# A change to a kernel

A Trainium2 kernel in raw Bass. Each change is traced through the code before it is run; then its result is given, and at the end why.

## The inputs

From the reference program:

~~~python
kernel_name = 'mk_gps_d1_gnn_r16_c44b5e'
~~~

The reference program's inputs, by name, type and shape:

~~~text
x: float32 [3125, 512]
src: int32 [53125]
dst: int32 [53125]
L0_gnn_Wq: float32 [2, 512, 512]
L0_gnn_bq: float32 [2, 512]
L0_gnn_Wk: float32 [2, 512, 512]
L0_gnn_Wv: float32 [2, 512, 512]
L0_gnn_Wo: float32 [2, 512, 512]
L0_gnn_bo: float32 [2, 512]
L0_gnn_W1: float32 [2, 128, 512]
L0_gnn_b1: float32 [2, 128]
L0_gnn_W2: float32 [2, 512, 128]
L0_gnn_b2: float32 [2, 512]
L0_gnn_g1: float32 [2, 512]
L0_gnn_beta1: float32 [2, 512]
L0_gnn_g2: float32 [2, 512]
L0_gnn_beta2: float32 [2, 512]
L0_gnn_ln_g: float32 [512]
L0_gnn_ln_b: float32 [512]
L0_mix_Wq: float32 [512, 512]
L0_mix_bq: float32 [512]
L0_mix_Wk: float32 [512, 512]
L0_mix_bk: float32 [512]
L0_mix_Wv: float32 [512, 512]
L0_mix_bv: float32 [512]
L0_mix_Wp: float32 [512, 512]
L0_mix_bp: float32 [512]
L0_ffn_Wg: float32 [512, 8]
L0_ffn_bg: float32 [8]
L0_ffn_W1: float32 [8, 512, 128]
L0_ffn_b1: float32 [8, 128]
L0_ffn_W2: float32 [8, 128, 512]
L0_ffn_b2: float32 [8, 512]
~~~

## The kernel

This version passes the check below. Parts that the changes do not touch are left out, as marked.

~~~python
from contextlib import ExitStack
import concourse.bass as bass
from concourse import mybir
P = 128
N, D, H, DH = 3125, 512, 8, 64
NT = 25
ROWS = [min(P, N - P * t) for t in range(NT)]
CHUNKS = [(c, min(512, N - c)) for c in range(0, N, 512)]
NCK = len(CHUNKS)
NE = 53125
ET = 416
EP = ET * P
# ... lines 13 to 18 left out
TB, TP = 4, 104
# ... lines 20 to 23 left out
CAP = 16
# ... lines 25 to 41 left out
NODE_TILES = [list(range(4 * c, min(4 * c + 4, NT))) for c in range(NCK)]
# ... lines 43 to 45 left out
    def up(self, by=1):
        self.n += by
        return self.sem, by
    def now(self):
        return self.sem, self.n
def uses(n, ring, slot):
    return len(range(slot, n, ring))
# ... lines 53 to 58 left out
def build(nc, A, out):
    with ExitStack() as ctx:
        pe, dve, act, pool, sp = nc.tensor, nc.vector, nc.scalar, nc.gpsimd, nc.sync
        def sb(name, shape, dt=F32):
            return ctx.enter_context(nc.sbuf_tensor(name, shape, dt))
        def sem(name):
# ... lines 65 to 70 stand in the diff
            stageR = under.enter_context(nc.sbuf_tensor("stageR", [P, 4, 512], F32R))
        stage = sb("stage", [P, 4, 512])
        work = sb("work", [P, 3, 512])
        rowsb = sb("rowsb", [P, 4, 512])
        ordE = sb("ordE", [P, ET])
        fvE = sb("fvE", [P, ET, 2])
# ... lines 77 to 85 left out
        qblk1 = sb("qblk1", [P, 4, 8, 32])
# ... lines 87 to 95 left out
        st = sb("st", [P, 4 * 7 * 6])
        mv = sb("mv", [P, NT, 2])
        rs = sb("rs", [P, NT])
        small = sb("small", [P, 64])
        same16, outside = small[:, 32:48], small[:, 48:64]
        blockc = st[:, 0:8].rearrange("p (x q) -> p x q", x=2)
        seg_t = st[:, 8:24].rearrange("p (k c) -> p k c", k=2)
        seg_f, rec4 = st[:, 24:26], st[:, 28:32]
        st4 = st[:, :].rearrange("p (f c s) -> p f c s", f=4, c=7)
        snB = mt[:, 0:ET]
        area = ctx.enter_context(ExitStack())
        def tensor(name, shape, dt=F32):
            return area.enter_context(nc.sbuf_tensor(name, shape, dt))
        with ExitStack() as under:
            under.enter_context(nc.sbuf_tensor("under_m0", [P, 3, 4, 512], F32))
            Mraw = under.enter_context(nc.sbuf_tensor("Mraw", [P, 3, 4, 512], F32))
            Mh = under.enter_context(nc.sbuf_tensor("Mh", [P, 3, 4, 512], F32R))
        with ExitStack() as under:
            under.enter_context(nc.sbuf_tensor("under_m1", [P, 3, 4, 512], F32))
            Ml = under.enter_context(nc.sbuf_tensor("Ml", [P, 3, 4, 512], F32R))
# ... lines 116 to 119 left out
        PS = [ctx.enter_context(nc.psum_tensor(f"ps{i}", [P, 512], F32)) for i in range(8)]
        KVd = [dram(f"KVd{l}", [N, 2 * D]) for l in range(2)]
        Qd = [dram(f"Qd{l}", [N, D]) for l in range(2)]
        aggd = [dram(f"aggd{l}", [AGG_ROWS, D]) for l in range(2)]
        mixd = dram("mixd", [N, D])
        nfd = dram("nfd", [ET, P])
        fixd = dram("fixd", [2, H, SEQ])
        step_v = Tally(sem("dve_step"))
        step_a = Tally(sem("act_step"))
        const_made = sem("const_made")
        filled = sem("filled")
# ... lines 131 to 135 left out
        w_hi, w_lo = sem("w_hi"), sem("w_lo")
# ... lines 137 to 141 left out
        x_hi, x_lo = sem("x_hi"), sem("x_lo")
        qkv_mm, q_out, kv_out = sem("qkv_mm"), sem("q_out"), sem("kv_out")
        st_out = [sem(f"st_out{i}") for i in range(4)]
        def fill_program():
            dve.memset(zero, 0.0).then_inc(filled, 1)
            dve.memset(Y0[:, 512 * (NT - 1):512 * NT - 256], 0.0).then_inc(filled, 1)
            dve.memset(Y0[:, 512 * NT - 256:512 * NT], 0.0).then_inc(filled, 1)
# ... lines 149 to 159 left out
        def first_loads():
# ... lines 161 to 164 left out
            sp.wait_ge(filled, 3)
# ... lines 166 to 176 left out
            for n in range(12):
                w, k = n // 4, n % 4
                if n >= 4:
                    sp.wait_ge(w_lo, n - 3)
# ... lines 181 to 193 left out
        def norm_x_dve(g):
            tiles = GROUPS[g]
            a, b = tiles[0], tiles[-1] + 1
            if g == 4:
                dve.wait_ge(filled, 3)
            dve.wait_ge(x_in[g], 32 if g == 4 else 16)
            for t in tiles:
                dve.bn_stats(out=st[:, 6 * t:6 * t + 6], in_=Yt0[:, t, :]).then_inc(ln_stat, 1)
            dve.wait_ge(ln_stat, b)
            for t in tiles:
                dve.bn_aggr(out=mv[:, t, :], in_=st[:, 6 * t:6 * t + 6]).then_inc(*step_v.up())
            dve.wait_ge(*step_v.now())
            dve.tensor_scalar(rs[:, a:b], mv[:, a:b, 1], EPS, None, ALU.add).then_inc(ln_var, 1)
            dve.wait_ge(ln_std, g + 1)
            dve.reciprocal(rs[:, a:b], rs[:, a:b]).then_inc(*step_v.up())
            dve.wait_ge(*step_v.now())
            for t in tiles:
                dve.tensor_scalar(Yt0[:, t, :], Yt0[:, t, :], mv[:, t, 0:1], rs[:, t:t + 1],
                                  ALU.subtract, ALU.mult).then_inc(xn_made, 1)
        def low_weights():
            for n in range(12):
                dve.wait_ge(w_hi, n + 1)
                dve.tensor_tensor(Wl0[:, n // 4, n % 4, :], stage[:, n % 4, :],
                                  Wh0[:, n // 4, n % 4, :].bitcast(F32), ALU.subtract).then_inc(w_lo, 1)
        def spread_act(g):
            a, b = GROUPS[g][0], GROUPS[g][-1] + 1
            act.wait_ge(ln_var, g + 1)
            act.activation(rs[:, a:b], rs[:, a:b], ACT.Sqrt).then_inc(ln_std, 1)
        def columns_act(t):
            r = ROWS[t]
            act.wait_ge(xt_turned, t + 1)
            act.activation(xT[:, :, P * t:P * t + r], k4(PS[4 + t % 2][:, :])[:, :, 0:r], ACT.Copy
                           ).then_inc(xt_made, 1)
        def high_weights():
            for n in range(12):
                act.wait_ge(w_in[n % 4], 16 * (n // 4 + 1))
                act.activation(Wh0[:, n // 4, n % 4, :], stage[:, n % 4, :], ACT.Copy).then_inc(w_hi, 1)
# ... lines 231 to 249 left out
        def index_dve():
            def done():
                dve.wait_ge(*step_v.now())
# ... lines 253 to 276 left out
            dve.scalar_tensor_tensor(out=toL, in0=iotaT[:, :], scalar=float(ET), in1=nodeL,
                                     op0=ALU.add, op1=ALU.subtract).then_inc(*step_v.up())
# ... lines 279 to 414 left out
        QKV_E = 3 * NT
        TURN0 = (0, 3 * NT)
        def qkv_dve(l, xs, beside):
            dve.wait_ge(row_in, ROW_Q[l])
            dve.tensor_scalar(rowsb[:, 0, :], rowsb[:, 0, :], 0.125, None, ALU.mult).then_inc(*step_v.up())
            def low(u):
                t = u % NT
                r = ROWS[t]
                dve.wait_ge(x_hi, TURN0[l] + u + 1)
                dve.tensor_tensor(xs[:, u % 2, 1, :, 0:r], xT[:, :, P * t:P * t + r],
                                  xs[:, u % 2, 0, :, 0:r].bitcast(F32), ALU.subtract).then_inc(x_lo, 1)
# ... lines 426 to 438 left out
        def qkv_act(l, xs, x_ready, head, tail):
            def high(u):
                t = u % NT
                r = ROWS[t]
                if u < NT:
                    x_ready(t)
                if u >= 2:
                    act.wait_ge(qkv_mm, QKV_E * l + products_of(u - 2))
                act.activation(xs[:, u % 2, 0, :, 0:r], xT[:, :, P * t:P * t + r], ACT.Copy).then_inc(x_hi, 1)
# ... lines 448 to 463 left out
        def qkv_pe(l, xs, Wh, Wl, beside):
            pe.wait_ge(w_lo, (12, 40)[l])
            for u in range(2 * NT):
                r = ROWS[u % NT]
                pe.wait_ge(x_lo, TURN0[l] + u + 1)
                for w in ((1, 2) if u < NT else (0,)):
# ... lines 470 to 475 left out
                    for k in range(4):
# ... lines 477 to 479 left out
                        mm = pe.matmul(PS[e % 4][0:r, :], xl, Wh[:, w, k, :], start=False, stop=(k == 3))
                    mm.then_inc(qkv_mm, 1)
                beside(u)
        def qkv_sp(l, beside):
            for e in range(QKV_E):
# ... lines 485 to 493 left out
                sp.dma_start(table[P * t:P * t + r, :], stage[0:r, e % 4, :]).then_inc(st_out[e % 4], 16)
        def kv_stored(e, l):
            for i in range(4):
                e.wait_ge(st_out[i], 16 * (l * uses(QKV_E, 4, i) + uses(2 * NT, 4, i)))
        def tables_stored(e, l):
            for i in range(4):
                e.wait_ge(st_out[i], 16 * (l + 1) * uses(QKV_E, 4, i))
        kb = [mt[:, 512 * i:512 * (i + 1)] for i in range(2)]
        vb = [h8(mt[:, 1024 + 520 * i:1024 + 520 * (i + 1)]) for i in range(2)]
        BD = k4(mt[:, 2064:2584])
        qs = [rowsb[:, 0, :], Y0[:, 12288:12800]]
        mixq = dram("mixq", [N, D])
# ... lines 506 to 512 left out
        def branch_pe():
            def context(t):
# ... lines 515 to 517 left out
                for h in range(H):
                    a, c = 64 * (h % 2), 65 * (h // 2)
                    mm = pe.matmul(PS[6][a:a + 64, c:c + 65], kb[u][0:r, DH * h:DH * (h + 1)], vb[u][0:r, h, :],
                                   start=(t == 0 and h < 2), stop=(t == NT - 1 and h >= 6), skip_group_check=True)
                mm.then_inc(m_ctx, 1)
            pe.wait_ge(w_lo, 24)
            for t in range(NT):
                r = ROWS[t]
                pe.wait_ge(x_lo, 2 * NT + t + 1)
                for w in range(3):
                    e = 3 * t + w
                    bank = PS[(QKV_E + e) % 4]
# ... lines 530 to 533 left out
                    for k in range(4):
# ... lines 535 to 537 left out
                        mm = pe.matmul(bank[0:r, :], xl, Mh[:, w, k, :], start=False, stop=(k == 3))
                    mm.then_inc(m_p, 1)
# ... lines 540 to 542 left out
        def branch_act():
            def high(t):
                r = ROWS[t]
                if t < 2:
                    act.wait_ge(qkv_mm, QKV_E - 1 + t)
                else:
                    act.wait_ge(m_p, 3 * (t - 1))
                act.activation(xs0[:, t % 2, 0, :, 0:r], xT[:, :, P * t:P * t + r], ACT.Copy).then_inc(x_hi, 1)
            high(0)
            high(1)
            for t in range(NT):
# ... lines 554 to 556 left out
                for h in range(H):
                    last = act.activation(b[:, DH * h:DH * (h + 1)], b[:, DH * h:DH * (h + 1)], ACT.Exp,
                                          bias=small[0:r, 8 + h:9 + h], accum_out=small[0:r, 16 + h:17 + h])
                last.then_inc(m_exp, 1)
                if t + 2 < NT:
                    high(t + 2)
                act.wait_ge(m_neg, 2 * t + 2)
                act.activation(q, q, ACT.Exp).then_inc(m_exp, 1)
        def branch_dve():
            def bank_of(e):
                dve.wait_ge(m_p, e + 1)
                return PS[(QKV_E + e) % 4]
            def low(t):
                r = ROWS[t]
                dve.wait_ge(x_hi, 2 * NT + t + 1)
                dve.tensor_tensor(xs0[:, t % 2, 1, :, 0:r], xT[:, :, P * t:P * t + r],
                                  xs0[:, t % 2, 0, :, 0:r].bitcast(F32), ALU.subtract).then_inc(x_lo, 1)
# ... lines 574 to 596 left out
            def query(t):
# ... lines 598 to 606 left out
                dve.tensor_tensor(h8(q), h8(q), s.unsqueeze(2).to_broadcast([r, H, DH]), ALU.subtract).then_inc(m_neg, 1)
# ... lines 608 to 616 left out
            low(0)
            dve.wait_ge(tab_turned, TURNED)
            dve.wait_ge(nf_out, 16)
            for i in range(2):
                dve.memset(vb[i][:, :, DH], 1.0).then_inc(filled, 1)
            dve.memset(BD, 0.0).then_inc(filled, 1)
            dve.wait_ge(row_in, 16 * 4)
            for t in range(NT):
                if t + 1 < NT:
                    low(t + 1)
# ... lines 627 to 629 left out
                if t == 0:
                    dve.wait_ge(filled, 6)
# ... lines 632 to 636 left out
            for i in range(2):
# ... lines 638 to 640 left out
                last = dve.tensor_copy(BD[a:a + 64, :, P + i:P + i + 1], acc[:, :, DH:DH + 1])
            last.then_inc(m_bd, 1)
# ... lines 643 to 664 left out
        for rest in (index_of_pe, index_of_act, index_of_dve):
            for _ in rest:
                pass
        qkv_sp(0, head_sp)
        branch_sp()
        branch_pe()
        branch_act()
        branch_dve()
        area.close()
# ... lines 674 to 679 stand in the diff
                under.enter_context(nc.sbuf_tensor(f"under_agg{l}", [P, 12800], F32))
                hi = [under.enter_context(nc.sbuf_tensor(f"aggH{l}_{i}", [P, 4, 512], F32R)) for i in range(2)]
                under.enter_context(nc.sbuf_tensor(f"under_row{l}", [P, 4, 512], F32))
                lo = under.enter_context(nc.sbuf_tensor(f"aggL{l}", [P, 4, 512], F32R))
            return hi, [lo, stageR]
        bgr = WA[:, 0].rearrange("p k o -> p (k o)")[:, 1200:1208]
        router = WA[:, 0].rearrange("p k o -> p (k o)")[:, 0:1200].rearrange("p (s e) -> p s e", s=6)
        aggH, aggL = agg_tensors(0)
        Y, G = tensor("Y1", [P, 12800]), tensor("G1", [P, 16, 512])
        def pair(G, i):
            return G[:, i:i + 2, :].rearrange("p a b -> p (a b)")
        def edge_views(Y, G, l):
            kvs = [Y[:, 1024 * i:1024 * (i + 1)] for i in range(12)]
            kT = [work[:, i, :] for i in range(3)]
            pT = [stage[:, 2, :]]
            spare = [WA[:, w, 2 * i:2 * i + 2, :].rearrange("p a b -> p (a b)") for w in range(3) for i in range(2)]
# ... lines 696 to 703 left out
            qblk = [pair(G, 8).rearrange("p (k b s) -> p k b s", k=4, b=8), qblk1[:, :, :, :]]
            onehot = [Y[:, 12288 + P * i:12288 + P * (i + 1)] for i in range(2)]
            return kvs, probs, qblk, onehot, kT, pT
        def join_views(Y, G):
            part = [G[0:TP, 4 * i:4 * i + 4, :] for i in range(2)]
            wide = [Y[0:H, 1024 * i:1024 * i + SEQ + 1] for i in range(5)]
            fixm, fixl = (Y[0:H, 5120 + 1024 * i:5120 + 1024 * i + SEQ].rearrange("p (t k) -> p t k", k=2)
                          for i in range(2))
            lastm, smin_l, ssum_l = (Y[:, 7168 + ET * i:7168 + ET * (i + 1)] for i in range(3))
            return part, wide, fixm, fixl, lastm, smin_l, ssum_l
        def crowd_views(Y):
            at = [9216]
            def take(p, n):
                ap = Y[0:p, at[0]:at[0] + n]
                at[0] += n
                return ap
            wide = [take(HC, P + 1) for _ in range(2)] + [take(HC, P) for _ in range(4)]
            return wide, take(P, HC), take(P, HC), take(P, P), [
                take(HC, 2 * NJ).rearrange("p (j k) -> p j k", k=2) for _ in range(2)]
        kvs, probs, qblk, onehot, kT, pT = edge_views(Y, G, 0)
        TURN_BANKS, SC, AG = [PS[2:5], PS[0:5]], [PS[5], PS[6]], PS[7]
# ... lines 725 to 733 left out
        g_in = sem("g_in")
# ... lines 735 to 737 left out
        def out_views(G):
            return k4(G[:, 10, :]), k4(G[:, 11, :]), G[:, 15, :], mt[:, 1536:2048], rowsb[:, 0, :], WA[:, 2]
# ... lines 740 to 743 left out
        def out_sp(views):
            qT, oT, qb, ob, outb, Wp = views
            sp.wait_ge(qkv_mm, QKV_E)
            sp.dma_start(Wp, kpo(A["MpT"])).then_inc(g_in, 16)
# ... lines 748 to 750 left out
            for i in range(2):
                sp.wait_ge(mq_st[i], 16 * uses(NT, 2, i))
# ... lines 753 to 762 left out
        def out_pe(views):
# ... lines 764 to 770 left out
            pe.wait_ge(g_in, 16)
            pe.wait_ge(m_bd, 1)
            for s in range(OUT * NT):
# ... lines 774 to 780 left out
                if k == 3:
# ... lines 782 to 787 left out
                    for f in range(4):
                        mm = pe.matmul(PS[1][0:r, 2 * f:2 * f + 2], qT[:, f, 0:r], BD[:, f, P:P + 2], start=(f == 0),
                                       stop=(f == 3), skip_group_check=True)
                    mm.then_inc(m_c, 1)
# ... lines 792 to 794 left out
                if k >= 10 and k < 14:
                    if k == 10:
                        pe.wait_ge(m_oe, t + 1)
                    mm = pe.matmul(PS[1][0:r, :], oT[:, k - 10, 0:r], Wp[:, k - 10, :], start=(k == 10), stop=(k == 13))
                    if k == 13:
                        mm.then_inc(m_b, 1)
# ... lines 801 to 825 left out
        def out_act(views):
            qT, oT, qb, ob, outb, Wp = views
            yield
            for s in range(OUT * NT):
                t, k = divmod(s, OUT)
                r = ROWS[t]
                if k == 1:
# ... lines 833 to 835 left out
                    act.activation(qT[:, :, 0:r], k4(PS[0][:, :])[:, :, 0:r], ACT.Copy).then_inc(m_qe, 1)
                if k == 8:
# ... lines 838 to 840 left out
                    act.activation(oT[:, :, 0:r], k4(PS[1][:, :])[:, :, 0:r], ACT.Copy).then_inc(m_oe, 1)
# ... lines 842 to 846 left out
        def turn_table(l):
# ... lines 848 to 859 left out
            for e, (kind, n) in enumerate(order):
# ... lines 861 to 882 left out
        def attend_pool(l, begin):
            KV = KVN[l]
            kv_stored(pool, l)
            if l == 0:
                pool.wait_ge(qkv_mm, QKV_E)
            else:
                pool.wait_ge(w2_mm, WO)
# ... lines 890 to 937 left out
        def attend_pe(l, side):
# ... lines 939 to 947 left out
            def turn_hot(j):
                pe.wait_ge(hot, NJ * l + j + 1)
                bank = bank_of("hot", j)
                mm = pe.transpose(bank[:, 0:P], onehot[j % 2], ident[:, :])
                if l == 0:
                    mm = pe.matmul(bank[:, P:P + 16], onehot[j % 2],
# ... lines 954 to 956 left out
            def turn_q(j):
                pe.wait_ge(q_in, 16 * (NJ * l + j + 1))
                bank = bank_of("q", j)
                for k in range(4):
                    mm = pe.transpose(bank[:, k * P:(k + 1) * P], qslot[:, k * P:(k + 1) * P], ident[:, :])
                mm.then_inc(turned, 1)
            def turn_k(n):
# ... lines 964 to 966 left out
                for k in range(4):
                    mm = pe.transpose(bank[:, k * P:(k + 1) * P], kvs[a][:, k * P:(k + 1) * P], ident[:, :])
                mm.then_inc(turned, 1)
            def turn_p(g):
                pe.wait_ge(normed, NQ * l + g + 1)
                bank = bank_of("p", g)
                for i in range(4):
                    mm = pe.transpose(bank[:, i * P:(i + 1) * P], pT[g % len(pT)][:, i * P:(i + 1) * P], ident[:, :])
                mm.then_inc(turned, 1)
            def score(n):
# ... lines 977 to 987 left out
                for k in range(4):
                    mm = pe.matmul(bank[32 * k:32 * k + 32, at], qblk[j % 2][:, k, 2 * (c % 4) + c // 4, :],
                                   kT[n % len(kT)][:, k * P:(k + 1) * P], start=False, stop=True, skip_group_check=True)
                mm.then_inc(sc, 1)
            def gather(g):
# ... lines 993 to 996 left out
                for h in range(H):
                    for i in range(4):
                        a = (4 * g + i) % KVN[l]
                        mm = pe.matmul(AG[32 * i:32 * i + 32, DH * h:DH * (h + 1)], probs[x][:, i, h, :],
# ... lines 1001 to 1028 left out
        def attend_dve(l, side, begin, work_free):
            def done():
                dve.wait_ge(*step_v.now())
# ... lines 1032 to 1092 left out
            for i in range(2):
                dve.memset(qblk[i], 0.0)
                last = dve.memset(probs[i], 0.0)
# ... lines 1096 to 1119 left out
        def attend_act(l, side, begin, work_free):
# ... lines 1121 to 1128 left out
            def empty_q(j):
# ... lines 1130 to 1133 left out
                for y in range(2):
                    r = slice(64 * y, 64 * y + 64)
                    last = act.activation(qblk[j % 2][r, :, :, CAP * y:CAP * (y + 1)],
                                          bank[r, :].rearrange("p (k b s) -> p k b s", k=4, b=8), ACT.Copy, scale=-1.0)
                last.then_inc(out_a, 1)
            def exps_of(g):
# ... lines 1140 to 1142 left out
                for i in range(4):
                    t = 4 * g + i
                    last = act.activation(pT[g % len(pT)][:, P * i:P * (i + 1)], SC[g % 2][:, P * i:P * (i + 1)], ACT.Exp,
# ... lines 1146 to 1176 left out
        def crowded(l):
# ... lines 1178 to 1322 left out
            def crowd_act():
                begin(act)
                for j in range(NJ):
# ... lines 1326 to 1338 left out
                    for c in range(NCH):
# ... lines 1340 to 1344 left out
                        for h in range(H):
                            last = act.activation(stage[:, 0, DH * h:DH * (h + 1)], PS[4][:, DH * h:DH * (h + 1)],
# ... lines 1347 to 1417 left out
        def setup_pe():
            for b in range(TB):
                last = pe.transpose(PS[4][0:1, b * TP:(b + 1) * TP], start[:, b:b + 1], ident[0:TP, 0:TP])
# ... lines 1421 to 1425 left out
            def done():
                dve.wait_ge(*step_v.now())
# ... lines 1428 to 1484 left out
        def join_pe(l):
            if l == 0:
                setup_pe()
            for kind in range(2):
                pe.wait_ge(*next_of(jd_seen))
                src = wide[kind][:, 0:SEQ].rearrange("p (t k) -> p t k", k=2)
                for i in range(8):
                    k, b = divmod(i, TB)
                    mm = pe.transpose(PS[4][0:TP, 64 * kind + i * H:64 * kind + i * H + H],
                                      src[:, b * TP:(b + 1) * TP, k], ident[0:H, 0:H])
            mm.then_inc(*jp_made.up())
            for i in range(8):
                k, b = divmod(i, TB)
                pe.wait_ge(sel, 8 * l + i + 1)
                for q in range(TB):
                    mm = pe.matmul(PS[q][0:TP, :], work[0:TP, i % 3, q * TP:(q + 1) * TP], part[k][:, b, :],
# ... lines 1501 to 1523 left out
        w1_mm, relu, w2_mm, ff_add = sem("w1_mm"), sem("relu"), sem("w2_mm"), sem("ff_add")
        WO = 4 * NCK
# ... lines 1526 to 1549 left out
        def is_normal(e, stage_no, c):
            e.wait_ge(nrm, NCK * stage_no + c + 1)
            e.wait_ge(nrm_a, NCK * stage_no + c + 1)
        def finish_pe(l):
            pe.wait_ge(wa_in, WA_IN[l])
            pe.wait_ge(w_lo, WO_CUT[l] + 4)
            def turn_row(t):
                r, bank, row = ROWS[t], PS[4 + t % 2], G[:, 8 + t % 4, :]
                pe.wait_ge(ag_in[t % 4], 16 * (l * uses(NT, 4, t % 4) + t // 4 + 1))
# ... lines 1559 to 1565 left out
            for c, (c0, cn) in enumerate(CHUNKS):
                hi, lo = aggH[c % 2], aggL[c % 2]
                cw = cn + cn % 2
                pe.wait_ge(ag_lo, NT * l + NODE_TILES[c][-1] + 1)
                for f in range(4):
                    if c:
                        pe.wait_ge(wo_add, WO * l + 4 * (c - 1) + f + 1)
                    else:
                        pe.wait_ge(join_ev, TB * l + f + 1)
                    for k in range(4):
                        wh, wl = WoH[:, k, f * P:(f + 1) * P], WoL[:, k, f * P:(f + 1) * P]
                        pe.matmul(PS[f][:, 0:cw], wl, hi[:, k, 0:cw], start=(k == 0), stop=False)
                        pe.matmul(PS[f][:, 0:cw], wh, hi[:, k, 0:cw], start=False, stop=False)
                        mm = pe.matmul(PS[f][:, 0:cw], wh, lo[:, k, 0:cw], start=False, stop=(k == 3))
                    mm.then_inc(wo_mm, 1)
                    if c + 1 < NCK and f < len(NODE_TILES[c + 1]):
                        turn_row(NODE_TILES[c + 1][f])
            for c, (c0, cn) in enumerate(CHUNKS):
                for i in range(5):
                    e = 5 * c + i
                    bank, o = PS[e % 4], e - 4
                    if o < 0:
                        pe.wait_ge(wo_add, WO * (l + 1))
                    elif o % 5 == 0:
                        pe.wait_ge(relu, NCK * l + o // 5 + 1)
                    else:
                        pe.wait_ge(ff_add, WO * l + 4 * (o // 5) + o % 5)
                    if i == 0:
                        is_normal(pe, 2 * l, c)
                        for k in range(4):
                            mm = pe.matmul(bank[:, 0:cn], W1[:, k, :], xT[:, k, c0:c0 + cn], start=(k == 0), stop=(k == 3))
                        mm.then_inc(w1_mm, 1)
                    else:
                        if i == 1:
                            pe.wait_ge(relu, NCK * l + c + 1)
                        pe.matmul(bank[:, 0:cn], W2[:, (i - 1) * P:i * P], work[:, c % 3, 0:cn], start=True, stop=True
                                  ).then_inc(w2_mm, 1)
        def finish_act(l, meanwhile):
            for c, (c0, cn) in enumerate(CHUNKS):
                for t in NODE_TILES[c]:
                    r, o0 = ROWS[t], P * t - c0
                    act.wait_ge(ag_tr, NT * l + t + 1)
                    if c >= 2:
                        act.wait_ge(wo_mm, WO * l + 4 * (c - 1))
                    act.activation(aggH[c % 2][:, :, o0:o0 + r], k4(PS[4 + t % 2][:, :])[:, :, 0:r], ACT.Copy
                                   ).then_inc(ag_ev, 1)
            def normalise(c):
                c0, cn = CHUNKS[c]
                for f in range(2, 4):
                    last = act.activation(xT[:, f, c0:c0 + cn], xT[:, f, c0:c0 + cn], ACT.Identity,
                                          bias=small[:, 4 + f:5 + f], scale=small[:, f:f + 1])
                last.then_inc(nrm_a, 1)
# ... lines 1618 to 1622 left out
            for c, (c0, cn) in enumerate(CHUNKS):
                if c + 1 < NCK:
                    normalise(c + 1)
                act.wait_ge(w1_mm, NCK * l + c + 1)
                if c >= 3:
                    act.wait_ge(w2_mm, WO * l + 4 * (c - 2))
                act.activation(work[:, c % 3, 0:cn], PS[5 * c % 4][:, 0:cn], ACT.Relu, bias=vec[:, C_B1 + l:C_B1 + l + 1]
# ... lines 1630 to 1633 left out
            for c in range(NCK):
                normalise(c)
        def finish_dve(l, meanwhile):
            def done():
                dve.wait_ge(*step_v.now())
            def coeffs(n, cg, cb):
                for f in range(4):
                    dve.bn_aggr(out=mv[:, f, :], in_=st4[:, f, :, :]).then_inc(*step_v.up())
                sc_, off = small[:, 0:4], small[:, 4:8]
                done()
                dve.tensor_scalar(sc_, mv[:, 0:4, 1], EPS, None, ALU.add).then_inc(ln_var, 1)
# ... lines 1645 to 1649 left out
                dve.tensor_tensor(off, mv[:, 0:4, 0], sc_, ALU.mult).then_inc(*step_v.up())
                done()
                dve.tensor_tensor(off, vec[:, cb + 4 * l:cb + 4 * l + 4], off, ALU.subtract).then_inc(coef, 1)
                dve.wait_ge(coef, n)
            def normalise(c):
                c0, cn = CHUNKS[c]
                for f in range(2):
                    last = dve.tensor_scalar(xT[:, f, c0:c0 + cn], xT[:, f, c0:c0 + cn], small[:, f:f + 1],
                                             small[:, 4 + f:5 + f], ALU.mult, ALU.add)
                last.then_inc(nrm, 1)
            def low_row(t):
                r, c = ROWS[t], t // 4
                o0 = P * t - CHUNKS[c][0]
                dve.wait_ge(ag_ev, NT * l + t + 1)
                dve.tensor_tensor(aggL[c % 2][:, :, o0:o0 + r], k4(PS[4 + t % 2][:, :])[:, :, 0:r],
                                  aggH[c % 2][:, :, o0:o0 + r].bitcast(F32), ALU.subtract).then_inc(ag_lo, 1)
# ... lines 1666 to 1669 left out
            for c, (c0, cn) in enumerate(CHUNKS):
                for f in range(4):
                    i = WO * l + 4 * c + f + 1
                    dve.wait_ge(wo_mm, i)
                    dve.scalar_tensor_tensor(out=xT[:, f, c0:c0 + cn], in0=PS[f][:, 0:cn],
                                             scalar=vec[:, C_BO + 4 * l + f:C_BO + 4 * l + f + 1],
                                             in1=xT[:, f, c0:c0 + cn], op0=ALU.add, op1=ALU.add).then_inc(wo_add, 1)
                    dve.wait_ge(wo_add, i)
                    dve.bn_stats(out=st4[:, f, c, :], in_=xT[:, f, c0:c0 + cn]).then_inc(*step_v.up())
                    if c + 1 < NCK and f < len(NODE_TILES[c + 1]):
# ... lines 1680 to 1684 left out
            for c, (c0, cn) in enumerate(CHUNKS):
                if c + 1 < NCK:
                    normalise(c + 1)
                for f in range(4):
                    i = WO * l + 4 * c + f + 1
                    dve.wait_ge(w2_mm, i)
                    if f == 2:
                        is_normal(dve, 2 * l, c)
                    dve.scalar_tensor_tensor(out=xT[:, f, c0:c0 + cn], in0=PS[(5 * c + f + 1) % 4][:, 0:cn],
                                             scalar=vec[:, C_B2 + 4 * l + f:C_B2 + 4 * l + f + 1],
                                             in1=xT[:, f, c0:c0 + cn], op0=ALU.add, op1=ALU.add).then_inc(ff_add, 1)
                    dve.wait_ge(ff_add, i)
                    dve.bn_stats(out=st4[:, f, c, :], in_=xT[:, f, c0:c0 + cn]).then_inc(*step_v.up())
            done()
            coeffs(2 * l + 2, C_G2, C_E2)
            for c in range(NCK):
                normalise(c)
        def nothing():
            pass
        def begin0(e):
# ... lines 1705 to 1707 left out
            e.wait_ge(mq_st[1], 16 * uses(NT, 2, 1))
# ... lines 1709 to 1719 left out
        for side in sides:
            for _ in side:
                pass
        part, wide, fixm, fixl, lastm, smin_l, ssum_l = join_views(Y, G)
# ... lines 1724 to 1742 left out
        def cut_act():
            for i in range(3):
                act.wait_ge(w_in[i], 64)
            for n in range(12):
                act.activation(Wh1[:, n // 4, n % 4, :], Wraw[:, n // 4, n % 4, :], ACT.Copy).then_inc(w_hi, 1)
        def cut_dve():
            dve.wait_ge(wo_mm, WO)
            for n in range(12):
                dve.wait_ge(w_hi, 28 + n + 1)
                dve.tensor_tensor(Wl1[:, n // 4, n % 4, :], Wraw[:, n // 4, n % 4, :],
                                  Wh1[:, n // 4, n % 4, :].bitcast(F32), ALU.subtract).then_inc(w_lo, 1)
        finish_sp(0)
        for i, w in enumerate(("WqT", "WkT", "WvT")):
            sp.dma_start(Wraw[:, i], kpo(A[w][1])).then_inc(w_in[i], 16)
        finish_pe(0)
        finish_act(0, cut_act)
        finish_dve(0, cut_dve)
        qkv_dve(1, xs1, idle)
        qkv_act(1, xs1, lambda t: is_normal(act, 1, t // 4), idle, idle)
        qkv_pe(1, xs1, Wh1, Wl1, idle)
# ... lines 1763 to 1770 stand in the diff
            e.wait_ge(qkv_mm, 2 * QKV_E)
        def work_free1(e):
            e.wait_ge(w2_mm, WO)
        attend_pool(1, begin1)
        attend_pe(1, iter(()))
        attend_dve(1, iter(()), begin1, work_free1)
# ... lines 1777 to 1789 left out
        finish_pe(1)
        finish_act(1, nothing)
        finish_dve(1, nothing)
        mo_tr, mo_ev = sem("mo_tr"), sem("mo_ev")
        res_mix, res_row, x2_made, xf_made = sem("res_mix"), sem("res_row"), sem("x2_made"), sem("xf_made")
        lg_mm, comb_made = sem("lg_mm"), sem("comb_made")
# ... lines 1796 to 1801 stand in the diff
        hid = [mt[:, 512 * s:512 * (s + 1)] for s in range(4)]
# ... lines 1803 to 1809 stand in the diff
        def down_no(c, x, i):
            return 36 * c + (x + 1) * len(NODE_TILES[c]) + i
        def fetch_res(t):
            r, u = ROWS[t], t % 2
            if t >= 2:
                sp.wait_ge(x2_made, t - 1)
# ... lines 1816 to 1839 left out
        def front_pe(c):
            tiles = NODE_TILES[c]
            for i, t in enumerate(tiles):
                e, r = turn_no(c, 0, i), ROWS[t]
                is_normal(pe, 3, c)
                if e >= 2:
                    pe.wait_ge(mo_ev, e - 1)
                for k in range(4):
                    mm = pe.transpose(PS[4 + e % 2][0:r, k * P:(k + 1) * P], xT[:, k, P * t:P * t + r], ident[:, :])
                mm.then_inc(mo_tr, 1)
# ... lines 1850 to 1858 left out
            for i, t in enumerate(tiles):
                e, r = turn_no(c, 1, i), ROWS[t]
                pe.wait_ge(xf_made, t + 1)
                pe.wait_ge(mo_ev, e - 1)
                for k in range(4):
                    mm = pe.transpose(PS[4 + e % 2][:, k * P:k * P + r], fx[t % 4][0:r, k * P:(k + 1) * P],
                                      ident[0:r, 0:r])
                mm.then_inc(mo_tr, 1)
# ... lines 1867 to 1869 left out
            pe.wait_ge(filled, 10)
            for i, t in enumerate(tiles):
                r = ROWS[t]
                pe.wait_ge(mo_ev, turn_no(c, 1, i) + 1)
                for k in range(4):
                    mm = pe.matmul(lgb[0:r, 8 * t:8 * t + 8], xT[:, k, P * t:P * t + r], wg[:, k, :],
                                   start=(k == 0), stop=(k == 3))
                if t == tiles[-1]:
                    mm.then_inc(lg_mm, 1)
# ... lines 1879 to 1883 left out
            for i, t in enumerate(tiles):
                e, r = turn_no(c, 2, i), ROWS[t]
                pe.wait_ge(mo_ev, e - 1)
                pe.transpose(PS[4 + e % 2][0:8, 0:r], comb[0:r, t, :], ident[0:r, 0:r]).then_inc(mo_tr, 1)
            yield
        def front_act(c):
            tiles = NODE_TILES[c]
            a, b = tiles[0], tiles[-1] + 1
            act.wait_ge(filled, 10)
# ... lines 1893 to 1899 stand in the diff
            act.wait_ge(ln_var, LN_MOE + 2 * c + 1)
            act.activation(rs[:, a:b], rs[:, a:b], ACT.Sqrt).then_inc(ln_std, 1)
            yield
            for t in tiles:
                if t % 2:
                    yield
            act.wait_ge(ln_var, LN_MOE + 2 * c + 2)
            act.activation(rs[:, a:b], rs[:, a:b], ACT.Sqrt).then_inc(ln_std, 1)
            yield
            yield
            for i, t in enumerate(tiles):
                e, r = turn_no(c, 1, i), ROWS[t]
                act.wait_ge(mo_tr, e + 1)
                act.activation(xT[:, :, P * t:P * t + r], k4(PS[4 + e % 2][:, :])[:, :, 0:r], ACT.Copy).then_inc(mo_ev, 1)
                if t % 2:
                    yield
            for t in tiles:
                if t % 2:
                    yield
            act.wait_ge(exp_arg, 2 + c + 1)
            act.activation(pr[:, a:b, :], pr[:, a:b, :], ACT.Exp).then_inc(exp_made, 1)
            yield
            yield
# ... lines 1923 to 1929 stand in the diff
            a, n = tiles[0], len(tiles)
            b = a + n
            def done():
                dve.wait_ge(*step_v.now())
            def spread(no):
                done()
                for t in tiles:
                    dve.bn_aggr(out=mv[:, t, :], in_=st[:, 6 * t:6 * t + 6]).then_inc(*step_v.up())
                done()
                dve.tensor_scalar(rs[:, a:b], mv[:, a:b, 1], EPS, None, ALU.add).then_inc(ln_var, 1)
                dve.wait_ge(ln_std, LN_MOE + no)
                dve.reciprocal(rs[:, a:b], rs[:, a:b]).then_inc(*step_v.up())
            for t in tiles:
                if t % 2:
                    yield
# ... lines 1945 to 1980 stand in the diff
            one = small[:, a:b]
            wide = one.unsqueeze(2).to_broadcast([P, n, 8])
            pr_, ta_, tx_, tc_, cb_ = (v[:, a:b, :] for v in (pr, ta, tb_, tc, comb))
            def tt(o, x, y, op):
                dve.tensor_tensor(o, x, y, op).then_inc(*step_v.up())
# ... lines 1986 to 1989 left out
            dve.wait_ge(lg_mm, c + 1)
# ... lines 1991 to 1993 left out
            dve.tensor_tensor(pr_, pr_, wide, ALU.subtract).then_inc(exp_arg, 1)
# ... lines 1995 to 2017 left out
        def ahead_of(front, c):
            return front(c + 1) if c + 1 < NCK else iter(())
        def moe_sp():
# ... lines 2021 to 2023 left out
            sp.wait_ge(wo_mm, 2 * WO)
            for k in range(4):
                sp.dma_start(Wm1[:, k], A["EW1"][:, k * P:(k + 1) * P, :].rearrange("e p f -> p e f")).then_inc(g_in, 16)
            sp.dma_start(Wm2, A["EW2"].rearrange("e f o -> f e o")).then_inc(g_in, 16)
            sp.dma_start(wg, A["Wg"].rearrange("(k p) e -> p k e", p=P)).then_inc(vec_in, 16)
            sp.dma_start(bgr, A["bg"].partition_broadcast(P)).then_inc(vec_in, 16)
            sp.wait_ge(w2_mm, 2 * WO)
            sp.dma_start(b2row, A["Eb2"]).then_inc(vec_in, 16)
# ... lines 2032 to 2034 left out
            for _ in front_sp(0):
                pass
            for c in range(NCK):
                ahead = ahead_of(front_sp, c)
                next(ahead, None)
                for x in range(8):
                    next(ahead, None)
                    for t in NODE_TILES[c]:
                        if t % 4 == 1:
# ... lines 2044 to 2050 stand in the diff
                sp.wait_ge(st_out[q], 16 * (2 * uses(QKV_E, 4, q) + uses(NT, 4, q)))
        def moe_pool():
            pool.wait_ge(wo_mm, 2 * WO)
            pool.iota(tc, pattern=[[0, NT], [-1, 8]], base=8, channel_multiplier=0,
                      allow_small_or_imprecise_dtypes=True).then_inc(const_made, 1)
            for c in range(NCK):
                front_pool(c)
        def moe_pe():
# ... lines 2059 to 2064 stand in the diff
                def up(x):
# ... lines 2066 to 2074 stand in the diff
                for i, t in enumerate(tiles):
                    r, d = ROWS[t], down_no(c, -1, i)
# ... lines 2077 to 2083 stand in the diff
                        up(x + 1)
                    next(ahead, None)
                    pe.wait_ge(gelu, 8 * c + x + 1)
                    for i, t in enumerate(tiles):
                        r, o0, d = ROWS[t], P * t - c0, down_no(c, x, i)
                        pe.wait_ge(dn_add, d - 2)
                        pe.matmul(down[d % 3][0:r, :], hid[(8 * c + x) % 4][:, o0:o0 + r], Wm2[:, x, :],
                                  start=True, stop=True).then_inc(dn_mm, 1)
                        if t % 4 == 1:
                            next(ahead, None)
# ... lines 2094 to 2101 stand in the diff
                    act.wait_ge(up_mm, u + 1)
                    if u >= 4:
                        cb, xb = divmod(u - 4, 8)
                        act.wait_ge(dn_mm, down_no(cb, xb, len(NODE_TILES[cb]) - 1) + 1)
                    act.activation(hid[u % 4][:, 0:cn], ups[u % 2][:, 0:cn], ACT.Gelu_apprx_tanh,
                                   bias=vec[:, C_MB1 + x:C_MB1 + x + 1]).then_inc(gelu, 1)
                ahead = ahead_of(front_act, c)
# ... lines 2109 to 2111 left out
                    if x < 7:
                        up(x + 1)
                    next(ahead, None)
                    for t in NODE_TILES[c]:
                        if t % 4 == 1:
                            next(ahead, None)
# ... lines 2118 to 2128 stand in the diff
                next(ahead, None)
# ... lines 2130 to 2144 stand in the diff
                    pass
        moe_sp()
        moe_pool()
        moe_pe()
        moe_act()
        moe_dve()
        area.close()
def kernel(**inputs):
# ... lines 2153 to 2158 left out
    it = a["dst"].dtype
    arrays = {
        "x": a["x"],
        "src": np.concatenate([a["src"], np.zeros(EP - NE, a["src"].dtype)]),
        "dst": np.concatenate([np.full(1, -1, it), a["dst"], np.full(EP - NE, N, it), np.full(1, N + 1, it)]),
# ... lines 2164 to 2178 left out
    out = nc.dram_tensor("out", (N, D), F32, kind="ExternalOutput").ap()
# ... lines 2180 to 2182 left out
~~~

## The check

Each version is built for the chip and then run in the instruction-level simulator with its race detector on. The run must end, and the outputs must be finite and agree with the reference within bounds. A version can fail by a data race, a semaphore race, a deadlock, NaN or inf, wrong values, a read of memory that it has not written, or a refusal by the build. The simulator fills memory that was never written with NaN and refuses most reads of bytes that still belong to an earlier tile.

## Change 1, to the kernel above

~~~diff
--- before.py
+++ after.py
@@ -65,6 +65,8 @@
             return ctx.enter_context(nc.semaphore(name))
         def dram(name, shape):
             return nc.dram_tensor(name, shape, F32, kind="Internal").ap()
+        with ExitStack() as under:
+            xTR = under.enter_context(nc.sbuf_tensor("xTR", [P, 4, N], F32R))
         xT = sb("xT", [P, 4, N])
         mt = sb("mt", [P, 2584])
         with ExitStack() as under:
@@ -674,6 +676,9 @@
         with ExitStack() as under:
             WoL = under.enter_context(nc.sbuf_tensor("WoL", [P, 4, 512], F32R))
             WoH = under.enter_context(nc.sbuf_tensor("WoH", [P, 4, 512], F32R))
+        with ExitStack() as under:
+            under.enter_context(nc.sbuf_tensor("under_up", [P, 4, 512], F32))
+            upH = under.enter_context(nc.sbuf_tensor("upH", [P, 4, 8, P], F32R))
         WA = sb("WA", [P, 3, 4, 512])
         def agg_tensors(l):
             with ExitStack() as under:
@@ -1763,8 +1768,15 @@
         qkv_sp(1, idle)
         area.close()
         aggH, aggL = agg_tensors(1)
+        YR = 12
+        with ExitStack() as under:
+            under.enter_context(nc.sbuf_tensor("under_xl", [P, 6144], F32))
+            xL = [under.enter_context(nc.sbuf_tensor(f"xL{i}", [P, 4, 512], F32R)) for i in range(2)]
+            xH_last = under.enter_context(nc.sbuf_tensor("xH_last", [P, 4, 64], F32R))
+            under.enter_context(nc.sbuf_tensor("under_ul", [P, 12800 - 6144 - 4352], F32))
+            upL = under.enter_context(nc.sbuf_tensor("upL", [P, 4, 8, P], F32R))
         Y, G = tensor("Y2", [P, 12800]), tensor("G2", [P, 16, 512])
-        Yt = Y[:, :].rearrange("p (t d) -> p t d", t=NT)
+        Yt = Y[:, 0:6144].rearrange("p (t d) -> p t d", t=YR)
         kvs, probs, qblk, onehot, kT, pT = edge_views(Y, G, 1)
         part, wide, fixm, fixl, lastm, smin_l, ssum_l = join_views(Y, G)
         def begin1(e):
@@ -1796,6 +1808,10 @@
         up_mm, gelu, dn_mm, dn_add = sem("up_mm"), sem("gelu"), sem("dn_mm"), sem("dn_add")
         Wm1 = G[:, 0:8, :].rearrange("p a b -> p (a b)").rearrange("p (k e f) -> p k e f", k=4, e=8)
         Wm2 = G[:, 8:16, :]
+        UP0 = 44
+        def flat8(ap):
+            ap = ap if ap is Wm1 else ap[:, :, :, :]
+            return ap.rearrange("p k e f -> p (k e f)").rearrange("p (n o) -> p n o", n=8)
         wg = router[:, 0, 0:32].rearrange("p (k e) -> p k e", k=4)
         b2row = work[0:8, 0, :]
         fx = [work[:, 1, :], work[:, 2, :], mt[:, 2048:2560], rowsb[:, 3, :]]
@@ -1803,7 +1819,7 @@
         lgb = PS[6]
         lg3 = lgb[:, 0:200].rearrange("p (t e) -> p t e", t=NT)
         pr, ta, tb_, tc, comb = (router[:, 1 + s, :].rearrange("p (t e) -> p t e", t=NT) for s in range(5))
-        cT = WA[0:8].rearrange("p w k o -> p (w k o)")[:, 2048:2048 + N]
+        cT = qblk1[0:8].rearrange("p k b s -> p (k b s)").rearrange("p (x n) -> p x n", x=2)
         ups, down = [PS[2], PS[7]], [PS[0], PS[1], PS[3]]
         def turn_no(c, kind, i):
             return 12 * c + kind * len(NODE_TILES[c]) + i
@@ -1893,7 +1909,9 @@
             for i, t in enumerate(tiles):
                 e, r = turn_no(c, 0, i), ROWS[t]
                 act.wait_ge(mo_tr, e + 1)
-                act.activation(Yt[0:r, t, :], PS[4 + e % 2][0:r, :], ACT.Copy).then_inc(mo_ev, 1)
+                if t >= YR:
+                    act.wait_ge(st_out[t % 4], 16 * (2 * uses(QKV_E, 4, t % 4) + (t - YR) // 4 + 1))
+                act.activation(Yt[0:r, t % YR, :], PS[4 + e % 2][0:r, :], ACT.Copy).then_inc(mo_ev, 1)
                 if t % 2:
                     yield
             yield
@@ -1923,7 +1941,14 @@
             for i, t in enumerate(tiles):
                 e, r = turn_no(c, 2, i), ROWS[t]
                 act.wait_ge(mo_tr, e + 1)
-                act.activation(cT[:, P * t:P * t + r], PS[4 + e % 2][0:8, 0:r], ACT.Copy).then_inc(mo_ev, 1)
+                act.activation(cT[:, c % 2, P * i:P * i + r], PS[4 + e % 2][0:8, 0:r], ACT.Copy).then_inc(mo_ev, 1)
+            act.wait_ge(lg_mm, c + 1)
+            act.wait_ge(x_lo, 5 * NT + b)
+            c0, cn = CHUNKS[c]
+            for k in range(4):
+                part_of_x = xTR[:, k, c0:c0 + cn] if c < NCK - 1 else xH_last[:, k, 0:cn]
+                last = act.activation(part_of_x, xT[:, k, c0:c0 + cn], ACT.Copy)
+            last.then_inc(x_hi, 1)
             yield
         def front_dve(c):
             tiles = NODE_TILES[c]
@@ -1945,36 +1970,50 @@
             yield
             for i, t in enumerate(tiles):
                 dve.wait_ge(mo_ev, turn_no(c, 0, i) + 1)
-                dve.bn_stats(out=st[:, 6 * t:6 * t + 6], in_=Yt[:, t, :]).then_inc(*step_v.up())
+                dve.bn_stats(out=st[:, 6 * t:6 * t + 6], in_=Yt[:, t % YR, :]).then_inc(*step_v.up())
             spread(2 * c + 1)
             yield
             dve.wait_ge(row_in, 128)
             done()
             for t in tiles:
                 r, u = ROWS[t], t % 2
-                dve.scalar_tensor_tensor(out=Yt[0:r, t, :], in0=Yt[0:r, t, :], scalar=mv[0:r, t, 0:1],
+                dve.scalar_tensor_tensor(out=Yt[0:r, t % YR, :], in0=Yt[0:r, t % YR, :], scalar=mv[0:r, t, 0:1],
                                          in1=rowsb[0:r, 1, :], op0=ALU.subtract, op1=ALU.mult).then_inc(*step_v.up())
                 done()
                 dve.wait_ge(res_row, t + 1)
-                dve.scalar_tensor_tensor(out=Yt[0:r, t, :], in0=Yt[0:r, t, :], scalar=rs[0:r, t:t + 1],
+                dve.scalar_tensor_tensor(out=Yt[0:r, t % YR, :], in0=Yt[0:r, t % YR, :], scalar=rs[0:r, t:t + 1],
                                          in1=stage[0:r, u, :], op0=ALU.mult, op1=ALU.add).then_inc(x2_made, 1)
                 if t % 2:
                     yield
             for t in tiles:
                 dve.wait_ge(x2_made, t + 1)
-                dve.bn_stats(out=st[:, 6 * t:6 * t + 6], in_=Yt[:, t, :]).then_inc(*step_v.up())
+                dve.bn_stats(out=st[:, 6 * t:6 * t + 6], in_=Yt[:, t % YR, :]).then_inc(*step_v.up())
             spread(2 * c + 2)
             yield
             done()
             for t in tiles:
                 if t >= 4:
                     dve.wait_ge(mo_tr, turn_no(c - 1, 1, t - 4 * c) + 1)
-                dve.tensor_scalar(fx[t % 4], Yt[:, t, :], mv[:, t, 0:1], rs[:, t:t + 1], ALU.subtract, ALU.mult
+                dve.tensor_scalar(fx[t % 4], Yt[:, t % YR, :], mv[:, t, 0:1], rs[:, t:t + 1], ALU.subtract, ALU.mult
                                   ).then_inc(xf_made, 1)
+            def low(t):
+                r, o0 = ROWS[t], P * t - CHUNKS[c][0]
+                part_of_x = xL[c % 2][:, :, o0:o0 + r]
+                dve.wait_ge(mo_ev, turn_no(c, 1, t - a) + 1)
+                if c >= 2:
+                    dve.wait_ge(up_mm, 8 * (c - 1))
+                dve.tensor_copy(part_of_x, xT[:, :, P * t:P * t + r]).then_inc(*step_v.up())
+                done()
+                dve.tensor_tensor(part_of_x, xT[:, :, P * t:P * t + r], part_of_x.bitcast(F32), ALU.subtract
+                                  ).then_inc(x_lo, 1)
             yield
             for t in tiles:
                 if t % 2:
                     yield
+                    low(t - 1)
+                    low(t)
+            if b % 2:
+                low(b - 1)
             for t in tiles:
                 if t % 2:
                     yield
@@ -2044,7 +2083,7 @@
                             next(ahead, None)
                 for i, t in enumerate(NODE_TILES[c]):
                     sp.wait_ge(dn_add, down_no(c, 7, i) + 1)
-                    sp.dma_start(out[P * t:P * t + ROWS[t], :], Yt[0:ROWS[t], t, :]).then_inc(st_out[t % 4], 16)
+                    sp.dma_start(out[P * t:P * t + ROWS[t], :], Yt[0:ROWS[t], t % YR, :]).then_inc(st_out[t % 4], 16)
                 for _ in ahead:
                     pass
             for q in range(4):
@@ -2059,6 +2098,7 @@
             for _ in front_pe(0):
                 pass
             pe.wait_ge(g_in, 96)
+            pe.wait_ge(w_lo, UP0 + 8)
             for c, (c0, cn) in enumerate(CHUNKS):
                 tiles = NODE_TILES[c]
                 n = len(tiles)
@@ -2066,9 +2106,13 @@
                     u = 8 * c + x
                     if u >= 2:
                         pe.wait_ge(gelu, u - 1)
+                    cw = cn + cn % 2
                     for k in range(4):
-                        mm = pe.matmul(ups[u % 2][:, 0:cn], Wm1[:, k, x, :], xT[:, k, c0:c0 + cn],
-                                       start=(k == 0), stop=(k == 3))
+                        hi = xTR[:, k, c0:c0 + cw] if c < NCK - 1 else xH_last[:, k, 0:cw]
+                        bank = ups[u % 2][:, 0:cw]
+                        pe.matmul(bank, upL[:, k, x, :], hi, start=(k == 0), stop=False)
+                        pe.matmul(bank, upH[:, k, x, :], hi, start=False, stop=False)
+                        mm = pe.matmul(bank, upH[:, k, x, :], xL[c % 2][:, k, 0:cw], start=False, stop=(k == 3))
                     mm.then_inc(up_mm, 1)
                 ahead = ahead_of(front_pe, c)
                 next(ahead, None)
@@ -2077,7 +2121,8 @@
                     pe.wait_ge(mo_ev, turn_no(c, 2, i) + 1)
                     if d >= 3:
                         pe.wait_ge(dn_add, d - 2)
-                    pe.matmul(down[d % 3][0:r, :], cT[:, P * t:P * t + r], b2row, start=True, stop=True).then_inc(dn_mm, 1)
+                    pe.matmul(down[d % 3][0:r, :], cT[:, c % 2, P * i:P * i + r], b2row, start=True, stop=True).then_inc(dn_mm, 1)
+                pe.wait_ge(x_hi, 5 * NT + c + 1)
                 up(0)
                 for x in range(8):
                     if x < 7:
@@ -2094,8 +2139,13 @@
                 for _ in ahead:
                     pass
         def moe_act():
-            for _ in front_act(0):
-                pass
+            def high(n):
+                act.wait_ge(g_in, 16 * (n // 2 + 2))
+                act.activation(flat8(upH)[:, n, :], flat8(Wm1)[:, n, :], ACT.Copy).then_inc(w_hi, 1)
+            act.wait_ge(w2_mm, 2 * WO)
+            for n, _ in enumerate(front_act(0)):
+                if n < 8:
+                    high(n)
             for c, (c0, cn) in enumerate(CHUNKS):
                 def up(x):
                     u = 8 * c + x
@@ -2118,11 +2168,16 @@
                 for _ in ahead:
                     pass
         def moe_dve():
-            dve.memset(Yt[:, NT - 1, :], 0.0).then_inc(filled, 1)
+            dve.memset(Yt[:, 0, :], 0.0).then_inc(filled, 1)
             dve.wait_ge(ev, 2 * NJ)
             dve.memset(lgb[:, 0:200], 0.0).then_inc(filled, 1)
-            for _ in front_dve(0):
-                pass
+            def low(n):
+                dve.wait_ge(w_hi, UP0 + n + 1)
+                dve.tensor_tensor(flat8(upL)[:, n, :], flat8(Wm1)[:, n, :], flat8(upH)[:, n, :].bitcast(F32), ALU.subtract
+                                  ).then_inc(w_lo, 1)
+            for n, _ in enumerate(front_dve(0)):
+                if 0 < n < 9:
+                    low(n - 1)
             for c in range(NCK):
                 tiles = NODE_TILES[c]
                 ahead = ahead_of(front_dve, c)
@@ -2130,15 +2185,15 @@
                 for i, t in enumerate(tiles):
                     r, d = ROWS[t], down_no(c, -1, i)
                     dve.wait_ge(dn_mm, d + 1)
-                    dve.tensor_tensor(Yt[0:r, t, :], down[d % 3][0:r, :], Yt[0:r, t, :], ALU.add).then_inc(dn_add, 1)
+                    dve.tensor_tensor(Yt[0:r, t % YR, :], down[d % 3][0:r, :], Yt[0:r, t % YR, :], ALU.add).then_inc(dn_add, 1)
                 for x in range(8):
                     next(ahead, None)
                     for i, t in enumerate(tiles):
                         r, d = ROWS[t], down_no(c, x, i)
                         dve.wait_ge(dn_mm, d + 1)
                         dve.wait_ge(dn_add, d - len(tiles) + 1)
-                        dve.scalar_tensor_tensor(out=Yt[0:r, t, :], in0=down[d % 3][0:r, :], scalar=comb[0:r, t, x:x + 1],
-                                                 in1=Yt[0:r, t, :], op0=ALU.mult, op1=ALU.add).then_inc(dn_add, 1)
+                        dve.scalar_tensor_tensor(out=Yt[0:r, t % YR, :], in0=down[d % 3][0:r, :], scalar=comb[0:r, t, x:x + 1],
+                                                 in1=Yt[0:r, t % YR, :], op0=ALU.mult, op1=ALU.add).then_inc(dn_add, 1)
                         if t % 4 == 1:
                             next(ahead, None)
                 for _ in ahead:
~~~

### Trace

1. Hunks, in order.
 - `xTR`, an F32R alias of `xT`.
 - `upH` on WA[:, 1:3].
 - `xL`, `xH_last` and `upL` laid over Y2/G2; `Yt` cut to a ring of YR = 12 tiles.
 - `UP0 = 44` and `flat8`.
 - `cT` moved from WA into `qblk1`, two slots.
 - `front_act`: ring copy with a new `st_out` wait.
 - `front_act` tail: cT copy, then the high part of x with new `lg_mm`, `x_lo` waits and an `x_hi` increment.
 - `front_dve`: ring indices and `low(t)` (xL, `x_lo`).
 - `moe_sp`: store from the ring.
 - `moe_pe`: `w_lo` wait, three-product up projection into PS[2]/PS[7], new `x_hi` wait.
 - `moe_act`: `high(n)` on `g_in`, `w_hi`.
 - `moe_dve`: memset of slot 0, `low(n)`, ring indices.

2. Layout. `under_xl` 6144 + two xL of 2048 each + xH_last 256 + `under_ul` 2304 = 12800 words. So `upL` starts where G2 starts and takes 4096 words, exactly G[:, 0:8], the bytes of `Wm1`. `low(n)` subtracts in place, element on element, after `high(n)` has read the chunk (`w_hi`). `upH` starts 2048 words into WA and ends at 6144, the end of WA; `router` and `bgr` stay in WA[:, 0]. Nothing extra is reserved, since each `under` stack closes before the real tensor.

3. Old contents under the new names. `upH` overwrites the second and third parts of WA, where WoH sits. `act.wait_ge(w2_mm, 2 * WO)` stands before the first `high`, after all Wo and W2 products. `Wm1` itself is loaded behind `sp.wait_ge(wo_mm, 2 * WO)`. These places close.

4. Counts. x_lo and x_hi: layer 0 gives 50, the branch 25, layer 1 another 50, so 125 = 5*NT. Chunk c then waits x_lo 125 + b and x_hi 125 + c + 1, one increment per tile and per chunk. For w_lo: 12 + 12 + 4 + 12 + 4 = 44, agreeing with UP0, if each Wo cut gives four as `WO_CUT[l] + 4` suggests.

5. In-place rounding of xT. Does a float32 reader come after the write through `xTR`? Gate products are covered by `lg_mm` c + 1, DVE's low parts by `x_lo`. The kind-0 transposes lie earlier through `mo_tr`. The up products read only hi and xL. Closed. `low` reuses xL[c % 2] behind `up_mm` 8*(c - 1), which covers chunk c - 2.

6. Last chunk: cn = 53, cw = 54. ACT writes xH_last columns 0:53, and PE reads 0:54. Column 53 is Y bytes at word 10240 + 64k + 53, in `Y`'s kv slice 10 of `edge_views`; whether that slice was filled lies in omitted lines. `hid` takes only 0:cn, so the extra output column reaches nothing. xL[0] column 53 still has chunk 4's data. This leaves a doubt rather than a shown fault.

7. cT. Slot c % 2 has 512 columns, enough for four tiles. Chunk c's copy reuses chunk c - 2's slot; ACT has by then waited `up_mm` for chunk c - 2, and those products follow the cT products on PE, whose matmuls complete in program order. Closed.

8. Generator interlock in chunk 0. ACT yields: indices 0, 1 after copies, 2, then 3 after the first `ln_var`; 4, 5; 6 after the second; 7. DVE runs low(0), low(1) at its indices 1, 2, before its first spread; these need high(0), high(1), which ACT issues at indices 0, 1. low(3), low(4) need high(3), high(4), issued before the second `ln_var` wait. low(7) at DVE index 8 needs high(7) at ACT index 7. No cycle.

9. `high(n)`: `act.wait_ge(g_in, 16 * (n // 2 + 2))`, that is 32, 32, 48, 48, 64, 64, 80, 80. Increments: Wp 16, long complete; then `for k in range(4): sp.dma_start(Wm1[:, k], ...).then_inc(g_in, 16)` and Wm2, 16, with no wait between the Wm1 loads. So four or five loads are in flight on one semaphore while ACT waits for 32. Can the second load's increment meet the wait meant for the first? The Trainium skill, under DMA: Bandwidth & Descriptors, states that two DMAs in flight sharing one semaphore can let the threshold pass before the earlier one has landed, and that completion is not FIFO per issuing engine. Wm1[:, 1]'s 16 (or partial counts) can satisfy 32 while Wm1[:, 0] is still arriving. Before the change the only printed waits on `g_in` were 16, with Wp alone, and 96, the full total, both unambiguous. Nothing closes this one.

10. Ring wait: `act.wait_ge(st_out[t % 4], 16 * (2 * uses(QKV_E, 4, t % 4) + (t - YR) // 4 + 1))`. For t = 12 the target is base + 16, tile 0's store; t = 16 asks base + 32, t = 24 base + 64. The arithmetic fits. But tile 4's store also increments st_out[0], and SP issues it after `dn_add` of chunk 1 with no wait on `st_out` before it. ACT reaches the t = 12 wait in `front_act(3)` during chunk 2. The same ambiguity may arise, though the stores are far apart in time. Formerly the printed code waited for these only at the final total.

11. Ring contents. t = 24 uses slot 0 with 53 rows; rows 53 to 127 hold tile 12's data, and the memset and tile 0 fill that slot beforehand. DVE's last `dn_add` on a slot precedes its store. The new transfers and F32R operands use legal memories: the up products write PSUM, ACT and DVE read SBUF. No refusal is visible.

12. Weighing. Layout, counts, the interlock and the in-place rounding hold. The first fault met is the staged `g_in` wait in `high(0)`: several unordered loads can meet the value 32. It is structural, present on any schedule a happens-before detector examines, even though values may come out right when loads finish in issue order. The `st_out` wait may be a second of the same kind. The expected report is a semaphore race; the alternative is that the detector treats one queue's completions as ordered, which would let the version through.

Verdict before the run: it fails with a semaphore race (chance of passing: 27 in 100).

### Result

The version failed with a semaphore race.

~~~text
SemaphoreRace: Activation (I-83744) waits for semaphore $190 g_in >= 32, which can be met by SP (I-81643) (incremented it to 32) and also by SP (I-81647) (incremented it to 96): on hardware the wait may pass after either.
~~~

## Trying a fix

Step 9 names this fault: in `high`, ACT's wait for `g_in` >= 32 can be met by SP's I-81643, which raised it to 32, or by I-81647, which raised it to 96. Only 96 counts every load. Step 10's `st_out` wait is covered too: with the added SP wait, each ring store must follow its predecessor's completion.

~~~diff
--- before.py
+++ after.py
@@ -2084,4 +2084,5 @@
                 for i, t in enumerate(NODE_TILES[c]):
                     sp.wait_ge(dn_add, down_no(c, 7, i) + 1)
+                    sp.wait_ge(st_out[t % 4], 16 * (2 * uses(QKV_E, 4, t % 4) + t // 4))
                     sp.dma_start(out[P * t:P * t + ROWS[t], :], Yt[0:ROWS[t], t % YR, :]).then_inc(st_out[t % 4], 16)
                 for _ in ahead:
@@ -2141,5 +2142,5 @@
         def moe_act():
             def high(n):
-                act.wait_ge(g_in, 16 * (n // 2 + 2))
+                act.wait_ge(g_in, 96)
                 act.activation(flat8(upH)[:, n, :], flat8(Wm1)[:, n, :], ACT.Copy).then_inc(w_hi, 1)
             act.wait_ge(w2_mm, 2 * WO)
~~~

At 96 all six loads are counted, and SP issues them without needing ACT's `high`, so no cycle appears. The new SP wait orders tile t's increments after those of tile t - 4, so ACT's ring target has one meaning; it waits only for stores already issued. The base of two layers agrees with the final wait. What remains is column 53 of `xH_last`, whose earlier contents rest on omitted lines, and any ordering the first message hid. Chance of passing: 79 in 100.

The patched version read memory that it had not written, or went out of bounds.

~~~text
RuntimeError: Attempt to read data for sbuf tensor xH_last (id: 71) accessed memory that's potentially conflicting with
  - Y2 (line 110, 
~~~

### A second try, on top of the first

The run shows the `g_in` report gone; a fault that it hid now shows. The message, cut after "Y2 (line 110,", says that a read through `xH_last` touched bytes conflicting with `Y2`. Step 6 came near it. For the last chunk cn = 3125 - 3072 = 53 and cw = 53 + 1 = 54. ACT writes `xH_last[:, k, 0:cn]`, columns 0 to 52, but PE's `hi` takes 0:cw. Column 53, at Y words 10240 + 64k + 53, was never written through `xH_last` and still belongs to `Y2`. The slice `xH_last[:, k, 0:cw]` set it off. A repair can write that column before `x_hi` rises. ACT can do so beside the other copies, under their waits. The low operand needs nothing: `low` filled all 512 columns of `xL[0]` in chunk 4.

~~~diff
--- before.py
+++ after.py
@@ -1946,4 +1946,6 @@
             act.wait_ge(x_lo, 5 * NT + b)
             c0, cn = CHUNKS[c]
+            if c == NCK - 1:
+                act.activation(xH_last[:, :, cn:cn + 1], xT[:, :, N - 1:N], ACT.Copy)
             for k in range(4):
                 part_of_x = xTR[:, k, c0:c0 + cn] if c < NCK - 1 else xH_last[:, k, 0:cn]
~~~

The extra ACT copy puts a rounded, finite value in column 53 for each k, ahead of the copy on the same engine that increments `x_hi`, so PE finds all 54 columns written through `xH_last`. No count changes, and column 53 lies inside the 64 reserved. Its product lands in a bank column that the Gelu copy never reads. `xT` is not rounded in place for this chunk, so the source is intact. Remaining risk is a third fault in the accuracy or in omitted lines. Chance of passing: 84 in 100.

The patched version passed the check.

The run confirms that the patched version passes in the simulator; it was not run on a chip. The patch cures both reported faults. With 96, `high` gives up rounding early `Wm1` parts while later loads are in flight. The added SP wait gives up overlap between ring stores sharing a semaphore. No message named `st_out`, so "each ring store must follow its predecessor's completion" is not proven by the runs. The code shows no further place to mend.

## Why change 1 failed

The rule follows the first message: a DMA's increment that a wait does not count must be ordered after that wait, or after the increments that the wait counts. Here the increments of the later loads are ordered after neither. Before the change, the printed waits on `g_in` asked either for `Wp` alone or for the full total, so neither picked one load out of several in flight.

The second run adds a rule about padded operands. A matmul that rounds its width up to an even number reads one column more than the data has. That column too has to be written through the tensor that is read; bytes left there under another tensor's name do not serve. Chunks 0 to 5 have cn = 512 and need no padding, so the last chunk alone meets this.

A chip can be harmed by the first fault (not run). The Trainium skill's DMA page reports stale data when two in-flight DMAs share a semaphore. Here `high(0)` could round bytes of `Wm1` that have not arrived, and `low(0)` could subtract with them. The second fault changes no result on a chip: column 53 of the operand reaches only column 53 of the product, and the Gelu copy reads `0:cn`. For that fault the last diff only satisfies the check.

The trace in hindsight. Step 9 decided the first message, with the right lines and totals.

Step 6 found the place of the second fault but left it as a doubt, resting on whether that kv slice was filled. The check refuses bytes that still belong to `Y2`, filled or not, and the unused output column does not excuse the read. The patched version writes that column.

Step 3 is loose: "the second and third parts of WA, where WoH sits". `WoH` takes words 2048 to 4096, the second part only. The conclusion there is unaffected.

Step 10 suspected a second race. No run reported it, and the patched version orders those stores. Whether a chip could pass that wait early is not run. Step 4 rested on the Wo cut counts, which are not printed.

To carry over. When a wait for a whole batch of DMAs is split into staged thresholds on one semaphore, check whether several of those loads can be in flight together. If they can, the full total, or a semaphore per load, identifies what has landed. When an operand's width is rounded up, check also that the padding column is written through the tensor that is read.
